# Depth of the per-word neighbour extraction in the neighbour-max phase

A Trainium2 kernel in raw Bass, reviewed for correctness before it was run.

## The reference

~~~python
import numpy as np
import jax
import jax.numpy as jnp
def _softmax(x, axis=-1):
    return jax.nn.softmax(x, axis=axis)
def _gelu(x):
    return jax.nn.gelu(x, approximate=True)
def _silu(x):
    return jax.nn.silu(x)
def _sigmoid(x):
    return jax.nn.sigmoid(x)
def _layernorm(x, axis=-1, eps=1e-5):
    m = jnp.mean(x, axis=axis, keepdims=True)
    v = jnp.var(x, axis=axis, keepdims=True)
    return (x - m) / jnp.sqrt(v + eps)
def _scatter_add(tgt, idx, src, axis=0):
    return tgt.at[idx].add(src)
def _segment_sum(src, seg, n):
    return jax.ops.segment_sum(src, seg, n)
kernel_name = 'mk_adj_resnorm_d4_adj_128_d11013'
def setup_inputs(seed: int = 0):
    np.random.seed(seed)
    _w = jnp.asarray
    def _rec_inputs():
        import jax
        import jax.numpy as jnp
        _gk = jax.random.key(seed)
        x = -0.000929 + 1 * jax.random.normal(jax.random.fold_in(_gk, 1), (8192, 128), jnp.float32)
        _a = jax.random.bernoulli(jax.random.fold_in(_gk, 2), 0.00195312, (8192, 8192))
        _a = jnp.logical_or(_a, jnp.swapaxes(_a, -1, -2))
        _a = jnp.logical_or(_a, jnp.eye(8192, dtype=bool))
        adj = _a.astype(jnp.int32)
        return x, adj
    x, adj = _rec_inputs()
    def _L0_gnn_setup():
        import jax
        import jax.numpy as jnp
        import numpy as np
        from jax import lax
        N = 8192
        F = 128
        CHUNK = 64
        key = jax.random.key(seed)
        kx, ka = jax.random.split(key)
        X = jax.random.normal(kx, (N, F), dtype=jnp.float32)
        adj = jax.random.randint(ka, (N, N), 0, 2, dtype=jnp.int32)
        return {'X': X, 'adj': adj}
    _L0_gnn_all = _L0_gnn_setup()
    _L0_gnn_in = {k: v for k, v in _L0_gnn_all.items() if k in ()}
    del _L0_gnn_all
    def _L1_gnn_setup():
        import jax, jax.numpy as jnp
        import numpy as np
        N = 8192
        IN = 128
        OUT = 128
        THR = 0.0001
        ALPHA = 0.2
        NEG = -1000000000.0
        key = jax.random.key(seed)
        k1, k2, k3, k4 = jax.random.split(key, 4)
        inp = jax.random.normal(k1, (N, IN), jnp.float32)
        W = jax.random.normal(k2, (IN, OUT), jnp.float32) * (1.414 * np.sqrt(2.0 / (IN + OUT)))
        a = jax.random.normal(k3, (2 * OUT, 1), jnp.float32) * (1.414 * np.sqrt(2.0 / (2 * OUT + 1)))
        adj = jax.random.randint(k4, (N, N), 0, 2, jnp.int32)
        return {'input': inp, 'W': W, 'a': a, 'adj': adj, 'M': N}
    _L1_gnn_all = _L1_gnn_setup()
    _L1_gnn_in = {k: v for k, v in _L1_gnn_all.items() if k in ('W', 'a', )}
    del _L1_gnn_all
    def _L2_gnn_setup():
        import jax, jax.numpy as jnp
        import numpy as np
        N = 8192
        IN_F = 128
        OUT_F = 128
        ALPHA = 0.2
        NEG_FILL = -9000000000000000.0
        key = jax.random.key(seed)
        k_adj, k_h, k_w, k_a = jax.random.split(key, 4)
        adj = jax.random.randint(k_adj, (N, N), 0, 2, dtype=jnp.int32)
        h = jax.random.normal(k_h, (N, IN_F), dtype=jnp.float32)
        W = jax.random.normal(k_w, (IN_F, OUT_F), dtype=jnp.float32) * (2.0 / (IN_F + OUT_F)) ** 0.5
        a = jax.random.normal(k_a, (2 * OUT_F, 1), dtype=jnp.float32) * (2.0 / (2 * OUT_F + 1)) ** 0.5
        return {'adj': adj, 'h': h, 'W': W, 'a': a}
    _L2_gnn_all = _L2_gnn_setup()
    _L2_gnn_in = {k: v for k, v in _L2_gnn_all.items() if k in ('W', 'a', )}
    del _L2_gnn_all
    def _L3_gnn_setup():
        import jax, jax.numpy as jnp
        import numpy as np
        NEG_INF = -1000000000.0
        key = jax.random.key(seed)
        k1, k2, k3, k4 = jax.random.split(key, 4)
        N, Fin, Fout = (8192, 128, 128)
        h = jax.random.normal(k1, (N, Fin), dtype=jnp.float32)
        adj = jax.random.randint(k2, (N, N), 0, 2, dtype=jnp.int32)
        W = jax.random.normal(k3, (Fin, Fout), dtype=jnp.float32) * (1.0 / np.sqrt(Fin))
        a = jax.random.normal(k4, (2 * Fout,), dtype=jnp.float32) * (1.0 / np.sqrt(2 * Fout))
        return {'h': h, 'adj': adj, 'W': W, 'a': a}
    _L3_gnn_all = _L3_gnn_setup()
    _L3_gnn_in = {k: v for k, v in _L3_gnn_all.items() if k in ('W', 'a', )}
    del _L3_gnn_all
    return {
        "x": x,
        "adj": adj,
        "L1_gnn_W": _L1_gnn_in["W"],
        "L1_gnn_a": _L1_gnn_in["a"],
        "L2_gnn_W": _L2_gnn_in["W"],
        "L2_gnn_a": _L2_gnn_in["a"],
        "L3_gnn_W": _L3_gnn_in["W"],
        "L3_gnn_a": _L3_gnn_in["a"],
    }
def reference(x, adj, L1_gnn_W, L1_gnn_a, L2_gnn_W, L2_gnn_a, L3_gnn_W, L3_gnn_a):
    import jax
    import jax.numpy as jnp
    def _L0_gnn_ref(X, adj):
        import jax
        import jax.numpy as jnp
        import numpy as np
        from jax import lax
        N = 8192
        F = 128
        CHUNK = 64
        neg = jnp.finfo(X.dtype).min
        mask = adj != 0
        n, f = X.shape
        def body(_, mrows):
            vals = jnp.max(jnp.where(mrows[:, :, None], X[None, :, :], neg), axis=1)
            has_nbr = jnp.any(mrows, axis=1)
            return (None, jnp.where(has_nbr[:, None], vals, jnp.zeros((), X.dtype)))
        _, out = lax.scan(body, None, mask.reshape(n // CHUNK, CHUNK, n))
        return out.reshape(n, f)
    def _L1_gnn_ref(input, W, a, adj, M):
        import jax, jax.numpy as jnp
        import numpy as np
        N = 8192
        IN = 128
        OUT = 128
        THR = 0.0001
        ALPHA = 0.2
        NEG = -1000000000.0
        h = input @ W
        a_src = a[:OUT, 0]
        a_dst = a[OUT:, 0]
        e = jax.nn.leaky_relu((h[:M] @ a_src)[:, None] + (h @ a_dst)[None, :], negative_slope=ALPHA)
        valid = (adj[:M] > 0) & (h.sum(axis=1) != 0)[None, :]
        att = jax.nn.softmax(jnp.where(valid, e, NEG), axis=1)
        att = jnp.where(valid, att, 0.0)
        L = valid.sum(axis=1).astype(h.dtype)
        top = att.max(axis=1)
        attention = jnp.where(att >= THR, att, 0.0) * L[:, None]
        attention = jnp.where((top > THR)[:, None], attention, 0.0)
        h_prime = attention @ h
        return jax.nn.elu(h[:M] + h_prime)
    def _L2_gnn_ref(adj, h, W, a):
        import jax, jax.numpy as jnp
        import numpy as np
        N = 8192
        IN_F = 128
        OUT_F = 128
        ALPHA = 0.2
        NEG_FILL = -9000000000000000.0
        Wh = h @ W
        Wh1 = Wh @ a[:OUT_F, :]
        Wh2 = Wh @ a[OUT_F:, :]
        e = jax.nn.leaky_relu(Wh1 + Wh2.T, ALPHA)
        attention = jnp.where(adj > 0, e, jnp.float32(NEG_FILL))
        attention = jax.nn.softmax(attention, axis=1)
        h_prime = attention @ Wh
        return jax.nn.elu(h_prime)
    def _L3_gnn_ref(h, adj, W, a):
        import jax, jax.numpy as jnp
        import numpy as np
        NEG_INF = -1000000000.0
        Fout = W.shape[1]
        Wh = h @ W
        a1, a2 = (a[:Fout], a[Fout:])
        s_key = Wh @ a1
        s_qry = Wh @ a2
        e = jax.nn.leaky_relu(s_qry[:, None] + s_key[None, :], negative_slope=0.2)
        scores = jnp.where(adj > 0, e, jnp.float32(NEG_INF))
        attention = jax.nn.softmax(scores, axis=1)
        h_prime = attention @ Wh
        return jax.nn.elu(h_prime)
    x = _layernorm(x + _L0_gnn_ref(x, adj), axis=-1)
    x = _layernorm(x + _L1_gnn_ref(x, L1_gnn_W, L1_gnn_a, adj, 8192), axis=-1)
    x = _layernorm(x + _L2_gnn_ref(adj, x, L2_gnn_W, L2_gnn_a), axis=-1)
    x = _layernorm(x + _L3_gnn_ref(x, adj, L3_gnn_W, L3_gnn_a), axis=-1)
    return x
_drawn_inputs = setup_inputs
def setup_inputs(seed=0):
    import zlib
    import numpy as np
    out = dict(_drawn_inputs(seed))
    spreads = {}
    factors = {}
    for name, (base, spread) in spreads.items():
        noise = np.random.default_rng([zlib.crc32(name.encode()), seed]).standard_normal(out[name].shape)
        drawn = base * np.exp(spread * noise) if base else spread * noise
        out[name] = jnp.asarray(drawn.astype(out[name].dtype))
    for name, factor in factors.items():
        out[name] = (out[name] * factor).astype(out[name].dtype)
    return out
~~~

## The kernel before

This version passed the check below.

Parts that the change does not touch are left out, as marked.

~~~python
from contextlib import ExitStack
import concourse.bass as bass
from concourse import mybir
F32 = mybir.dt.float32
BF16 = mybir.dt.bfloat16
FP8 = mybir.dt.float8e4
I32 = mybir.dt.int32
U32 = mybir.dt.uint32
U8 = mybir.dt.uint8
ALU = mybir.AluOpType
ACT = mybir.ActivationFunctionType
AXX = mybir.AxisListType.X
P = 128
N = 8192
F = 128
T = N // P
HALF = N // 2
WORD = 16
WPG = P // WORD
NW = N // WORD
EXPONENT = 0x7F800000
MORE = 8
DEEP = 4
SLOTS = 36
SIZES = (8, 8, 8, 4, 4, 4)
GROUPS = len(SIZES)
FIRST = [sum(SIZES[:g]) for g in range(GROUPS)]
SURE = 3
SRT = (SLOTS + 7) // 8 * 8
CI = 512
NC = N // CI
TC = CI // P
TRB = 8
HT = HALF // P // TRB
BIG = 3.0e38
EPS = 1e-5
THR = 1e-4
TINY = 1e-30
QJ = T // 4
RATIOS_AT = 56
SPREAD_AT = 54
CHAIN = 2
WR = 4
AR = 4
EXPO_AT = 46
def hold(eng, sem, value):
    eng.wait_ge(sem, value)
    if not isinstance(value, int):
        eng.sem_inc(SPARE[0], 1)
SPARE = []
SEMS = []
class Phase:
    def __init__(self, nc):
        self.nc, self.all = nc, []
    def __enter__(self):
        SEMS[:] = [self.take]
        return self
    def take(self, name):
        self.all.append(self.nc.alloc_semaphore(name=name))
        return self.all[-1]
    def __exit__(self, *_):
        self.nc.all_engine_barrier()
        self.nc.clear_and_free_semaphores(self.all)
        self.nc.all_engine_barrier()
class Steps:
    def __init__(self, eng, sem, base=0):
        self.eng, self.sem, self.base, self.n = eng, sem, base, 0
    def did(self, ins):
        self.n += 1
        ins.then_inc(self.sem, 1)
    def settle(self):
        self.eng.wait_ge(self.sem, self.base + self.n)
    def do(self, ins):
        self.did(ins)
        self.settle()
class Tally:
    def __init__(self, eng, sem, start=0):
        self.eng, self.sem, self.n = eng, sem, 0
        self.reg = eng.alloc_register(f"tally_{sem.name}")
        eng.reg_mov(self.reg, start)
    def wait(self, n=1):
        self.eng.reg_add(self.reg, self.reg, n)
        hold(self.eng, self.sem, self.reg)
    def did(self, ins):
        self.n += 1
        ins.then_inc(self.sem, 1)
    def settle(self):
        n, self.n = self.n, 0
        self.wait(n)
    def do(self, ins):
        self.did(ins)
        self.settle()
def neighbour_max(nc, x, adj, mask_t, x_ext, nm, deg, consts):
    ident_b, powers, code_no = consts
    with ExitStack() as ctx:
        sb = lambda n, s, d: ctx.enter_context(nc.sbuf_tensor(n, s, d))
        sem = SEMS[0]
        adjb = sb("adjb", [P, 2, HALF], I32)
        maskb = sb("maskb", [P, 2, HALF], BF16)
        stage = sb("stage", [P, T, CI], FP8)
        ring = sb("ring", [P, SLOTS, F], F32)
        xs = sb("xs", [P, 3, T, F], BF16)
        codes = sb("codes", [P, NW], F32)
        high = sb("high", [P, NW], F32)
        keys = sb("keys", [P, NW + (DEEP - 1) * MORE], F32)
        many = sb("many", [P, MORE], F32)
        many_no = sb("many_no", [P, MORE], I32)
        many_high = sb("many_high", [P, MORE], F32)
        srt = sb("srt", [P, SRT], F32)
        bit = sb("bit", [P, SRT], I32)
        base = sb("base", [P, SRT], I32)
        pad = sb("pad", [P, SRT], F32)
        junk = sb("junk", [P, T], F32)
        idx = sb("idx", [P, 2, SRT], U32)
        part = sb("part", [P, GROUPS + T // 8, F], F32)
        need = sb("need", [P, 2, 4], BF16)
        need_i = sb("need_i", [1, 2, 4], I32)
        pen = sb("pen", [P, 2, T], BF16)
        pen_t = sb("pen_t", [T, 2, P], BF16)
        counts = sb("counts", [P, T], F32)
        several = sb("several", [P, T], F32)
        found = sb("found", [P, T], F32)
        due = sb("due", [P, T], F32)
        missed = sb("missed", [P, 1], F32)
        missed_all = sb("missed_all", [P, 1], F32)
        flag = sb("flag", [P, 1], I32)
        ones = sb("ones", [P, 1], BF16)
        tp = [ctx.enter_context(nc.psum_tensor(f"tp{i}", [P, TRB, P], BF16)) for i in range(2)]
        cnt = ctx.enter_context(nc.psum_tensor("cnt", [P, T], F32))
        code_ps = ctx.enter_context(nc.psum_tensor("code_ps", [P, T, WPG], F32))
        pen_ps = tp[0][0:T, 0, :]
        need_ps = tp[0][0:1, 1, 0:8].bitcast(F32)
        sums = [ctx.enter_context(nc.psum_tensor(f"sums{i}", [P, 8, F], F32)) for i in range(2)]
        x_in = sem("x_in")
        x_copied = sem("x_copied")
        split = sem("split")
        low_ready = sem("low_ready")
        low_in = sem("low_in")
        adj_in = [sem("adj_in0"), sem("adj_in1")]
        mask_ready = sem("mask_ready")
        transposed = sem("transposed")
        evacuated = sem("evacuated")
        stage_out = sem("stage_out")
        counted = sem("counted")
        cnt_used = sem("cnt_used")
        pen_ready = sem("pen_ready")
        need_made = sem("need_made")
        need_in = sem("need_in")
        pen_turned = sem("pen_turned")
        pen_in = sem("pen_in")
        sums_ready = sem("sums_ready")
        sums_used = sem("sums_used")
        dve_step = sem("dve_step")
        idx_ready = sem("idx_ready")
        gathered = [sem(f"gathered{g}") for g in range(SURE)]
        blanked = sem("blanked")
        rest_ready = sem("rest_ready")
        ring_used = sem("ring_used")
        missed_ready = sem("missed_ready")
        missed_shared = sem("missed_shared")
        flag_ready = sem("flag_ready")
        fb_adj = sem("fb_adj")
        fb_adj_used = sem("fb_adj_used")
        fb_x = sem("fb_x")
        fb_step = sem("fb_step")
        nm_done = sem("nm_done")
        block = ctx.enter_context(nc.Block())
        lim = xs[:, :, :, :].rearrange("p k t f -> p (k t f)").bitcast(F32)[:, 0:N]
        FJ = 64
        xb = stage[:, :, :].rearrange("p a b -> p (a b)").bitcast(F32)
        tmp = adjb[:, :, :].rearrange("p h n -> p (h n)").bitcast(F32)
        @block.sync
        def _(sp):
            sp.dma_start(nm[:, :, :], x.rearrange("(t p) f -> p t f", p=P)).then_inc(x_in, 16)
            for h in range(2):
                sp.dma_start(adjb[:, h, :], adj[0:P, h * HALF:(h + 1) * HALF]).then_inc(adj_in[h], 16)
            with sp.Fori(1, T) as t:
                for h in range(2):
                    hold(sp, mask_ready, t * 2 - 1 + h)
                    sp.dma_start(adjb[:, h, :], adj[bass.ds(t * P, P), h * HALF:(h + 1) * HALF]).then_inc(adj_in[h], 16)
            sp.wait_ge(flag_ready, 1)
            more = sp.value_load(flag[0:1, 0:1], min_val=0, max_val=1)
            with sp.If(more != 0):
                with sp.Fori(0, T) as t:
                    hold(sp, fb_adj_used, t + 1)
                    sp.dma_start(adjb[:, :, :].rearrange("p h n -> p (h n)"), adj[bass.ds(t * P, P), :]).then_inc(fb_adj, 16)
                    with sp.Fori(0, N // FJ) as s:
                        hold(sp, fb_step, (t * (N // FJ) + s) * 3 + 1)
                        sp.dma_start(
                            xb, x[bass.ds(s * FJ, FJ), :].rearrange("j f -> (j f)").partition_broadcast(P),
                        ).then_inc(fb_x, 16)
        @block.gpsimd
        def _(pool):
            pool.dma_start(x_ext[0:N, :], x).then_inc(x_copied, 16)
            pool.wait_ge(low_ready, 1)
            pool.dma_start(x_ext[N:N + 1, :], part[0:1, 0, :]).then_inc(low_in, 16)
            pool.wait_ge(x_copied, 16)
            pool.wait_ge(low_in, 16)
            blanks = Tally(pool, blanked, 1)
            extra = Tally(pool, low_in, 16)
            pool.sem_inc(blanked, 1)
            def gather(k, g, done):
                for s in range(FIRST[g], FIRST[g] + SIZES[g]):
                    pool.indirect_dma_start(ring[:, s, :], None, x_ext,
                                            bass.IndirectOffsetOnAxis(ap=idx[:, k, s:s + 1], axis=0)).then_inc(done, 16)
            def rest_in():
                extra.wait(0)
                blanks.wait(0)
                pool.sem_inc(rest_ready, 1)
            def tile(t, k, first=False):
                hold(pool, idx_ready, t + 1)
                for g in range(SURE):
                    hold(pool, ring_used, t * GROUPS + g + 1)
                    gather(k, g, gathered[g])
                    if g == 0 and not first:
                        rest_in()
                hold(pool, need_in, t + 1)
                for g in range(SURE, GROUPS):
                    hold(pool, ring_used, t * GROUPS + g + 1)
                    rows = pool.value_load(need_i[0:1, k, g - SURE:g - SURE + 1], min_val=0, max_val=P)
                    with pool.If(rows != 0):
                        gather(k, g, low_in)
                        pool.reg_add(extra.reg, extra.reg, 16 * SIZES[g])
# ... lines 224 to 310 left out
        def _(dve):
# ... lines 312 to 330 left out
            def extract(t, k, first=False):
# ... lines 332 to 356 left out
                do(nc.vector.tensor_tensor(out=bits(y), in0=bits(y), in1=many_no[:, :], op=ALU.bitwise_xor))
                for d in range(DEEP - 1):
                    do(nc.vector.tensor_scalar(bits(many_high[:, :]), bits(y), EXPONENT, None, ALU.bitwise_and), 2 + d if d else None)
                    did(nc.vector.tensor_tensor(out=bits(keys[:, NW + d * MORE:NW + (d + 1) * MORE]), in0=bits(many_high[:, :]), in1=many_no[:, :], op=ALU.bitwise_or))
# ... lines 361 to 427 left out
def first_norm(nc, x, X, deg, has, stats):
    with ExitStack() as ctx:
        sem = SEMS[0]
        bn = ctx.enter_context(nc.sbuf_tensor("bn0", [P, T, 6], F32))
        xin = ctx.enter_context(nc.sbuf_tensor("xin", [P, T, F], F32))
# ... lines 433 to 463 left out
def attention_layer(nc, layer, W, a_src, a_dst, mask_t, X, has, stats, rstd, ident, lastrow, nhd, dest):
    cut = layer == 1
    with ExitStack() as ctx:
        sb = lambda n, s, d: ctx.enter_context(nc.sbuf_tensor(f"{n}_{layer}", s, d))
        def sem(n):
            return SEMS[0](f"{n}_{layer}")
        XT = sb("XT", [P, N], F32)
        GX = sb("GX", [P, T, F], F32)
        Wn = sb("Wn", [P, F], F32)
        WT = sb("WT", [P, F], F32)
# ... lines 474 to 479 left out
        D = sb("D", [P, 1], F32)
        nb = sb("nb", [P, 3], F32)
        E = sb("E", [P, T], F32)
        G = sb("G", [P, T], F32)
# ... lines 484 to 488 left out
        banks = [ctx.enter_context(nc.psum_tensor(f"bank{i}_{layer}", [P, 512], F32)) for i in range(8)]
        with ExitStack() as pctx:
            if cut:
                B = pctx.enter_context(nc.sbuf_tensor("B_1", [P, T], F32))
                rest = pctx.enter_context(nc.sbuf_tensor("rest_1", [P, T], F32))
# ... lines 494 to 500 left out
            NG = T // 4
# ... lines 502 to 638 left out
        PO = CI // 2
# ... lines 640 to 920 left out
def program(nc, x, adj, W1, a1, W2, a2, W3, a3, out):
    mask_t = nc.dram_tensor("mask_t", [NC, P, T * CI], U8, kind="Internal").ap()
    x_ext = nc.dram_tensor("x_ext", [N + 1, F], F32, kind="Internal").ap()
    nhd = nc.dram_tensor("nhd", [1, N], F32, kind="Internal").ap()
    with ExitStack() as ctx:
        SPARE[:] = [ctx.enter_context(nc.semaphore("spare"))]
        sb = lambda n, s, d: ctx.enter_context(nc.sbuf_tensor(n, s, d))
        X = sb("X", [P, T, F], F32)
# ... lines 929 to 935 left out
        with Phase(nc), ExitStack() as c0:
            sb0 = lambda n, s, d: c0.enter_context(nc.sbuf_tensor(n, s, d))
# ... lines 938 to 940 left out
            with ExitStack() as c1:
                power_i = c1.enter_context(nc.sbuf_tensor("power_i", [P, WPG], I32))
# ... lines 943 to 972 left out
        with Phase(nc), ExitStack() as c2:
            nohas = c2.enter_context(nc.sbuf_tensor("nohas", [P, T], F32))
            nhT = c2.enter_context(nc.sbuf_tensor("nhT", [T, P], F32))
            tps = c2.enter_context(nc.psum_tensor("tps", [T, P], F32))
# ... lines 977 to 1018 left out
_INS = ["x", "adj", "L1_gnn_W", "L1_gnn_a", "L2_gnn_W", "L2_gnn_a", "L3_gnn_W", "L3_gnn_a"]
def kernel(**inputs):
# ... lines 1021 to 1025 left out
    for name in _INS:
# ... lines 1027 to 1030 left out
        args.append(nc.dram_tensor(f"in_{name}", a.shape, mybir.dt.from_np(a.dtype), kind="ExternalInput").ap())
    out = nc.dram_tensor("out", (N, F), F32, kind="ExternalOutput").ap()
# ... lines 1033 to 1036 left out
~~~

## The change

The neighbour-max phase packs each row of the adjacency mask into 512 words of 16 columns and sorts one key per word to get gather indices. Words holding several neighbours get extra keys, up to `MORE` words per row and `DEEP - 1` further bits per word. The change sets `DEEP` to 1, so only the top neighbour of each word becomes a key, `keys` shrinks to `NW` columns, and the strip loop emits nothing. Rows that lose a neighbour this way are left to the missed-count check and its exhaustive second path.

~~~diff
--- before.py
+++ after.py
@@ -19,9 +19,9 @@
 WPG = P // WORD
 NW = N // WORD
 EXPONENT = 0x7F800000
 MORE = 8
-DEEP = 4
+DEEP = 1
 SLOTS = 36
 SIZES = (8, 8, 8, 4, 4, 4)
 GROUPS = len(SIZES)
 FIRST = [sum(SIZES[:g]) for g in range(GROUPS)]
~~~

## The check

The check is the build for the chip, then a run in the instruction-level simulator with its race detector on. The run must end, and the outputs must be finite and agree with the reference within bounds. The ways it can end:

A. it passes
B. a data race: two accesses to the same memory (SBUF, PSUM or DRAM) that nothing orders, a PSUM bank conflict among them
C. a semaphore race: a wait that different increments can meet, or an increment or clear that is not ordered with a wait and can change what the wait sees
D. deadlock or hang: instructions wait on each other for ever, whether the build finds the cycle, the simulator stops, or the run times out
E. NaN or inf turns up in an output or on the way
F. wrong values: finite, but they differ from the reference by more than the check allows
G. a read of memory that was never written or still holds another tile's data, or an access out of bounds
H. the build refuses the kernel: no space, an operand or instruction that the hardware rules do not allow, or a check of the builder such as low-precision accumulation
I. the chip stops the program with an error

## The review, before the run

**Sizes and layout.** `keys` becomes `[P, 512]`, still a legal source for an eight-wide maximum. SBUF use only falls. PSUM is untouched: `tp` takes 2 banks, `cnt` 1, `code_ps` 1 and `sums` 4, which is all eight 2 KiB banks that the Trainium skill's PSUM page gives. `SRT`, `SLOTS`, `idx` and the gather groups do not depend on `DEEP`. A zero-width slice is possible only if a hidden line slices `keys[:, NW:]`. None is visible.

**Ordering of `keys`.** The first 512 columns are written before the strip loop. `do(... bitwise_xor)` then settles the engine's own counter. The removed `did(...)` writes take their own increments with them, and `Tally.settle` counts what was emitted. That counter therefore stays consistent.

**How often the result is incomplete.** Edge probability is 1 - (1 - 1/512)^2 = 0.0039, about 33 neighbours per row with the diagonal. There are 528 pairs, and each pair shares a word with probability about 15/8191. That is roughly one shared word per row, thousands over 8192 rows. `counts` and `several` suggest that column tiles holding one neighbour go through `sums`, but a shared word lies in a tile with several. With `DEEP = 1` the second neighbour has no key, so `found` must fall short of `due`. Correct values then depend on `missed` and `flag`.

**The exhaustive path.** `with sp.If(more != 0)` now runs for all rows. It makes 64 × 128 = 8192 trips, each a broadcast load of 8192 fp32 to 128 partitions (4 MiB, 32 GiB in all). `hold(sp, fb_step, (t * (N // FJ) + s) * 3 + 1)` implies 24576 Vector steps, and `fb_x` climbs to 131072.
- The aliases fit: `xb` on `stage` is 32768 bytes, `tmp` on `adjb` is 8192 words, and `lim` takes 8192 of 12288 words of `xs`.
- Reuse of `xb` is held by `fb_step`, and reuse of `adjb` by `fb_adj_used`.
- The order between the last `stage_out` reads and the first `xb` write is hidden.
- Host time for this path is a real risk, because the run has to end.

**Least trusted place: the second argument of `do` in the loop.** The call is `do(nc.vector.tensor_scalar(bits(many_high[:, :]), ...), 2 + d if d else None)`.
- It cannot order the instruction's inputs. The instruction is already emitted when `do` receives it, so a `wait_ge`, the wait that the visible helpers use, comes after it.
- A count of steps to wait for does not fit either. The values would be nothing, 3 and 4, while a `did`/`settle` pair already knows its own count.
- The Trainium skill's VectorE page says a same-engine read-after-write needs a semaphore, so these tiny dependent operations leave gaps. A numbered job issued between `did` and `settle` is the natural reading.
- With that reading the loop carries jobs 3 and 4. `part` has `T // 8` = 8 slots fed by `sums`, which suits jobs 0 to 7 spread through `extract`.

An empty loop drops those two jobs for every tile whose jobs `extract` issues. Assume the kernel's usual absolute waits over two `sums` buffers:
- After jobs 0 to 2, `sums_used` has three real increments.
- The Tensor engine may fill batches 3 and 4, then needs the release of batch 3 before it can fill batch 5.
- The Vector engine goes straight to job 5 and waits for batch 5 to be ready. Neither moves.

If the waits were running tallies instead, two columns of `part` would never be written and the batches would be misaligned. This rests on hidden lines. If the argument means something harmless, the outcome depends on the exhaustive path being correct and quick enough.

**Pool side.** `hold(pool, ring_used, t * GROUPS + g + 1)` expects six releases per tile. If the numbered jobs were ring folds, pool would starve in the same way. `rest_in` needs `idx_ready` for the next tile first, so folds of groups 3 to 5 inside `extract` are unlikely.

**Numerics.** Attention layers and norms are unchanged, and the maximum is exact on the exhaustive path.

Chances: A 0.29, B 0.05, C 0.02, D 0.44, E 0.04, F 0.08, G 0.05, H 0.02, I 0.01.

Forecast: D

## The result

The version deadlocked.

~~~text
DeadlockException: Deadlock detected!
simulate(): machine quiescent with 50 timeline(s) still parked — deadlock:
  core 0 I-1056: parked on SemWait { wait: SyncWait { sync_type: semaphore, id: 112, ant_name: Some("transposed"), wait_mode: sem_ge_imm, wait_value: Some(25), wait_reg: None }, receive_overhead_ns: 8 }
  core 0 I-1058: parked on DeviceAcquire { device: Engine { engine: Activation, component: WAIT_STAGE }, role: OTHER, parts: DeviceParts { mask: 65535, mode: 0 } }
  core 0 I-1060: parked on DeviceAcquire { device: Engine { engine: Activation, component: WAIT_STAGE }, role: OTHER, parts: DeviceParts { mask: 65535, mode: 0 } }
  core 0 I-1062: parked on DeviceAcquire { device: Engine { engine: Activation, component: WAIT_STAGE }, role: OTHER, parts: DeviceParts { mask: 65535, mode: 0 } }
  core 0 I-1064: parked on DeviceAcquire { device: Engine { engine: Activation, component: WAIT_STAGE }, role: OTHER, parts: DeviceParts { mask: 65535, mode: 0 } }
  core 0 I-1066: parked on DeviceAcquire { device: Engine { engine: Activation, component: WAIT_STAGE }, role: OTHER, parts: DeviceParts { mask: 65535, mode: 0 } }
  core 0 I-1068: parked on DeviceAcquire { device: Engine { engine: Activation, component: WAIT_STAGE }, role: OTHER, parts: DeviceParts { mask: 65535, mode: 0 } }
  core 0 I-1070: parked on DeviceAcquire { device: Engine { engine: Activation, component: WAIT_STAGE }, role: OTHER, parts: DeviceParts { mask: 65535, mode: 0 } }
  core 0 I-1072: parked on DeviceAcquire { device: Engine { engine: Activation, component: WAIT_STAGE }, role: OTHER, parts: DeviceParts { mask: 65535, mode: 0 } }
  core 0 I-124: parked on SemWait { wait: SyncWait { sync_type: semaphore, id: 111, ant_name: Some("mask_ready"), wait_mode: sem_ge_reg, wait_value: None, wait_reg: Some("SP_tmp_121") }, receive_overhead_ns: 0 }
  core 0 I-1940: parked on DeviceAcquire { device: Engine { engine: PE, component: WAIT_STAGE }, role: OTHER, parts: DeviceParts { mask: 65535, mode: 0 } }
  core 0 I-1940: parked on SemWait { wait: SyncWait { sync_type: semaphore, id: 123, ant_name: Some("sums_used"), wait_mode: sem_ge_imm, wait_value: Some(6), wait_reg: None }, receive_overhead_ns: 29 }
  core 0 I-1941: parked on DeviceAcquire { device: Engine { engine: PE, component: WAIT_STAGE }, role: OTHER, parts: DeviceParts { mask: 65535, mode: 0 } }
  core 0 I-1942: parked on DeviceAcquire { device: Engine { engine: PE, component: WAIT_STAGE }, role: OTHER, parts: DeviceParts { mask: 65535, mode: 0 } }
[cut]
~~~

## The repair

A later version passed the same check. Against the failing version:

~~~diff
--- before.py
+++ after.py
@@ -14,21 +14,21 @@
 N = 8192
 F = 128
 T = N // P
 HALF = N // 2
 WORD = 16
 WPG = P // WORD
 NW = N // WORD
 EXPONENT = 0x7F800000
 MORE = 8
-DEEP = 1
-SLOTS = 36
-SIZES = (8, 8, 8, 4, 4, 4)
+DEEP = 4
+SLOTS = 24
+SIZES = (4, 4, 4, 4, 4, 4)
 GROUPS = len(SIZES)
 FIRST = [sum(SIZES[:g]) for g in range(GROUPS)]
 SURE = 3
 SRT = (SLOTS + 7) // 8 * 8
 CI = 512
 NC = N // CI
 TC = CI // P
 TRB = 8
 HT = HALF // P // TRB
~~~

## Why

**The fault.** `DEEP = 1` empties `for d in range(DEEP - 1):` inside `extract`. That loop does more than add keys. Its `do(...)` call carries a second argument, `2 + d if d else None`. With `DEEP = 4` the trips d = 0, 1, 2 pass nothing, 3 and 4. With `DEEP = 1` no trip runs, so 3 and 4 are never passed.

The body of that `do` is left out. The reading that fits is a numbered job, issued in the gap between a dependent instruction and its wait. The job consumes a batch of `sums` into `part` and gives the buffer back through `sums_used`. The call is emitted per `extract`, so both jobs vanish wherever `extract` issued them.

**Code order.** On the Vector engine, jobs 0 to 2 would come before the loop, 3 and 4 in it, and 5 onward after it. The failing version steps from the `bitwise_xor` line to whatever follows the loop. The Tensor engine's program is left out; taken as independent of `DEEP`, it still sets out to produce every batch.

**The arithmetic.** The message shows a PE instruction, I-1940, parked on `sums_used` with `wait_value: Some(6)`, an immediate. There are two `sums` buffers. Suppose two opening increments mark both as free. The shown wait `hold(pool, ring_used, t * GROUPS + g + 1)` asks for 1 at its very first use, so this code appears to use opening increments elsewhere. Batch b then waits for b + 1, and 6 belongs to batch 5. Opening increments plus releases of batches 0, 1 and 2 make 5. The missing one is the release of batch 3, the first dropped job.

On the Vector side, the next job would be 5. It waits for batch 5 to be ready, and batch 5 is what PE cannot start. On this reading PE waits for a release that is no longer in the program, and Vector waits for PE.

**The other parked engines** look downstream. Activation is parked on `transposed` at 25, and PE makes the transposes. SP is parked on `mask_ready` by register, before reloading `adjb`.

**The repair.** `DEEP = 4` restores the three trips and so the two numbered calls. That removes the cause and does not merely silence the check. `SLOTS = 24` and `SIZES = (4, 4, 4, 4, 4, 4)` have nothing to do with the deadlock. The version before the change passed with `SLOTS = 36`, the old `SIZES` and `DEEP = 4`, and `GROUPS` is 6 either way. Setting `DEEP` back alone therefore gives a version already known to pass.

The coupling stays in the repaired code: by the same argument `DEEP = 3` would drop number 4 (not run). Issuing jobs 3 and 4 from places outside the loop would remove this coupling (not run).

**Not settled.** The visible part of the message does not show where Vector and Pool stand. The bodies of `do`, the opening value of `sums_used` and the PE code are left out, so the batch number is an inference from the value 6. No result shows whether `DEEP = 1` with the jobs kept would give correct values through the exhaustive path.

## On a chip

It would hang on a chip too: PE would wait on a semaphore value that never arrives, and the Trainium skill's "Debugging Trainium Hangs" page gives unsatisfiable semaphore waits as a cause of kernel-level hangs. This rests on that page and the simulator's message; nothing was run on a chip.

## The review in hindsight

The review's forecast was right. The deciding step was refusing to read the second argument of `do(..., 2 + d if d else None)` as a step count and treating it as a "numbered job issued between `did` and `settle`". From that it derived that "An empty loop drops those two jobs for every tile" and that the Tensor engine "needs the release of batch 3 before it can fill batch 5". The PE wait on `sums_used` at 6 fits this exactly if there are two opening increments.

It marked the point as resting on hidden lines, which was fair. Its claim that Vector waits for batch 5 is still not visible in the message.

The exhaustive path took much of the review as a rival risk. Nothing in the visible message is parked on a semaphore of that path, so its correctness and cost remain untested.

## What to carry to other kernels

Before changing a constant that sets a loop's trip count, list everything the loop body emits, including work that other engines wait for, hidden in a helper's extra argument. An argument computed from the loop index, such as `2 + d if d else None`, can be a schedule position that the rest of the program relies on. For each semaphore with absolute waits, recount the increments at the new trip count, above all when it is zero.
